# A change to a kernel

A Trainium2 kernel in raw Bass. Each change is traced through the code before it is run; then its result is given, and at the end why.

## The inputs

From the reference program:

~~~python
kernel_name = 'mk_gnn_preln_d4_gnn_r16_3ef119'
~~~

The reference program's inputs, by name, type and shape:

~~~text
x: float32 [6250, 128]
src: int32 [100000]
dst: int32 [100000]
edge_attr_32: float32 [100000, 32]
edge_attr_32_n2: float32 [100000, 32]
edge_attr_64: float32 [100000, 64]
edge_attr_64_n2: float32 [100000, 64]
edge_type_16: int32 [100000]
edge_weight: float32 [100000]
L0_gnn_eps: float32 [1]
L1_gnn_W_node: float32 [128, 128]
L1_gnn_b_node: float32 [128]
L1_gnn_conv_weight: float32 [3, 128, 128]
L1_gnn_w_ih: float32 [384, 128]
L1_gnn_w_hh: float32 [384, 128]
L1_gnn_b_ih: float32 [384]
L1_gnn_b_hh: float32 [384]
L2_gnn_weight: float32 [8, 128, 128]
L2_gnn_comp: float32 [16, 8]
L2_gnn_attn_w1: float32 [320, 128]
L2_gnn_attn_b1: float32 [128]
L2_gnn_attn_w2: float32 [128, 1]
L2_gnn_attn_b2: float32 [1]
L2_gnn_update: float32 [128, 128]
L3_gnn_W: float32 [128, 128]
L3_gnn_b: float32 [128]
~~~

## The kernel

This version passes the check below. Parts that the changes do not touch are left out, as marked.

~~~python
from contextlib import ExitStack, nullcontext
import concourse.bass as bass
from concourse import mybir
ALU = mybir.AluOpType
ACT = mybir.ActivationFunctionType
AX = mybir.AxisListType
F32 = mybir.dt.float32
BF16 = mybir.dt.bfloat16
I32 = mybir.dt.int32
U32 = mybir.dt.uint32
P = 128
D = 128
N = 6250
E = 100000
GN = 4
NG = -(-N // (P * GN))
NT = NG * GN
NP = NT * P
BLK = -(-N // P)
PAD_NODE = BLK * P - 1
R, B = 16, 8
LAYERS = 3
# ... lines 23 to 25 left out
BANK = 512
LN_EPS = 1e-5
TB = 112
NB = 7
ET = TB * NB
EP = ET * P
FULL = E // P
REST = E - FULL * P
# ... lines 34 to 43 stand in the diff
EW_N = E // EW_P
# ... lines 45 to 51 stand in the diff
C_MAX = (TB * P + (CH - 1) * BLK) // CH
T3_TB, T3_NB = 99, 8
T3 = T3_TB * T3_NB
S3 = T3 + BLK - 1
FULL3 = S3 // RD
ASIDE = T3 * KC
B4 = 4
HALF = NRD // 2
CHUNKS = NB * KC
PASS_L0, PASS_L1, PASS_L2, PASS_L3 = 0, 1, 1 + LAYERS, 2 + LAYERS
PASS_PLACE = PASS_L1
# ... lines 63 to 69 stand in the diff
def tile_at(step):
# ... lines 71 to 77 stand in the diff
        def sb(name, shape, dt=F32):
            return ctx.enter_context(nc.sbuf_tensor(name, shape, dt))
        def sem(name):
            return ctx.enter_context(nc.semaphore(name))
        def dram(name, shape, dt=F32):
            return nc.dram_tensor(name, shape, dt, kind="Internal").ap()
# ... lines 84 to 97 stand in the diff
        ident = sb("ident", [P, P])
        before = sb("before", [P, P])
        before_b = sb("before_b", [P, P], BF16)
# ... lines 101 to 107 stand in the diff
        tcol3 = sb("tcol3", [T3_TB, T3_NB])
        thr3 = sb("thr3", [T3_TB, T3_NB])
        X = sb("X", [P, NT, D])
        HNA = sb("HNA", [P, NT, W1])
        HN = HNA[:, :, 0:D]
        HTA = sb("HTA", [P, NT * W1])
        HT = HTA[:, 0:NP]
        acc3 = HTA[:, :].rearrange("p (t c) -> p t c", c=W1)
        HG = sb("HG", [P, GN, D])
        HS = sb("HS", [P, GN, D])
        gate = sb("gate", [P, T3_NB * SW // 2])
# ... lines 119 to 124 left out
        nbias = sb("nbias", [P, NT])
# ... lines 126 to 151 stand in the diff
        rows0 = 4 * EW_C * DE + EW_N
        rows = HTA[0:TB, rows0:rows0 + 2 * NB * P].rearrange("p (k b c) -> p k b c", k=2, b=NB)
# ... lines 154 to 182 stand in the diff
        pre_w = gate[0:BLK, 3 * BANK:3 * BANK + NB * P].rearrange("s (b c) -> s b c", b=NB)
        hi_f = gate[:, 0:ET]
# ... lines 185 to 190 left out
        rel3 = hs_t
        ix_d = ix_src
        b3_i = w_l[:, :].bitcast(I32)
        key3 = sb("key3", [T3_TB, T3_NB])
# ... lines 195 to 206 left out
        L3_rows = big[:, 0:SC * P].rearrange("p (c x) -> p c x", c=SC)
        bounds_w = big[0:BLK, SC * P:(SC + 2) * P].rearrange("s (k c) -> s k c", k=2)
        bb3 = gate[:, 0:S3]
        of_b3 = gate[0:BLK, S3:2 * S3]
        own3 = gate[:, S3:2 * S3]
        end3 = gate[:, 2 * S3:3 * S3]
# ... lines 213 to 218 stand in the diff
        b_hh = sb("b_hh", [P, 3])
# ... lines 220 to 232 left out
        ab2 = sb("ab2", [R, 1])
# ... lines 234 to 240 stand in the diff
        s_iota = sem("s_iota")
# ... lines 242 to 247 left out
        s_tabc = sem("s_tabc")
        s_x = [sem(f"s_x{k}") for k in range(XC)]
        s_w = sem("s_w")
        s_rdy = sem("s_rdy")
        s_tr = sem("s_tr")
# ... lines 253 to 258 stand in the diff
        s_ews = sem("s_ews")
        s_qst = sem("s_qst")
        s_qld = [sem("s_qld0"), sem("s_qld1")]
        s_qrdy = sem("s_qrdy")
# ... lines 263 to 265 left out
        s_pl = sem("s_pl")
# ... lines 267 to 274 left out
        s_sct = [sem(f"s_sct{q}") for q in range(4)]
# ... lines 276 to 282 left out
        s_g = [sem(f"s_g{u}") for u in range(RD)]
        s_mm = sem("s_mm")
# ... lines 285 to 290 left out
        s_hst = sem("s_hst")
# ... lines 292 to 304 left out
        s_aw = sem("s_aw")
        s_gs = sem("s_gs")
# ... lines 307 to 322 left out
        def stores(phase):
            return b("hst", phase)
# ... lines 325 to 330 left out
        def rounds(eng, r0, r1):
            return nullcontext(r0) if r1 == r0 + 1 else eng.Fori(r0, r1)
        def group(t, g):
# ... lines 334 to 339 stand in the diff
            for c in range(c0, c1):
                t = i * GN + c // 4
                if t < BLK:
# ... lines 343 to 348 stand in the diff
        def _(sp):
            for s in (s_hst, *s_ts):
                sp.sem_inc(s, 16)
            sp.wait_ge(s_pad, 1)
            for k in range(XC - 1):
                at = slice(k * XT, (k + 1) * XT)
# ... lines 355 to 390 left out
                .then_inc(s_zd, 16)
# ... lines 392 to 402 stand in the diff
                at = bass.ds(c * EW_C, EW_C)
                sp.dma_start(za[:, q, 0, :, :], z_dram[:, at, :]).then_inc(s_ewl[q], 16)
                sp.dma_start(za[:, q, 1, :, :], e_dram[:, at, :]).then_inc(s_ewl[q], 16)
# ... lines 406 to 413 left out
            def h_store(phase, src, ready, at):
                with sp.Fori(0, NG) as i:
                    sp.wait_ge(ready, i + at + 1)
# ... lines 417 to 432 stand in the diff
            t_out = t_rows.rearrange("(t p r) d -> p t (r d)", p=P, r=R)
            def table_out(h):
                def step(i):
                    for t in range(i * GN + 2 * h, min(BLK, i * GN + 2 * h + 2)):
                        for e in range(2):
                            sp.wait_ge(s_te[e], 1 + 2 * (t + 1))
                        sp.dma_start(t_out[:, t, :], t_buf[t % 2]).then_inc(s_ts[t % 2], 16)
                return step
            def rows_out(i):
# ... lines 442 to 447 stand in the diff
                sp.wait_ge(s_a6, b("a6", N3) + i + 1)
                sp.dma_start(out_of[:, bass.ds(i * GN, GN), :], HS[:]).then_inc(s_hst, 16)
            sp.wait_ge(s_a6, b("a6", N3) + NG)
# ... lines 451 to 453 left out
        def _(pool):
# ... lines 455 to 470 left out
            nc.gpsimd.iota(thr3[:], [[KC * T3_TB, T3_NB]], base=KC - 1, channel_multiplier=KC,
# ... lines 472 to 482 stand in the diff
                nc.gpsimd.tensor_tensor(rstd[:, at], var_e[:, at], mhalf[:], ALU.pow).then_inc(s_rs, 1)
                pool.wait_ge(s_rs, b("ln", phase) + i + 1)
                nc.gpsimd.tensor_tensor(nbias[:, at], nmean[:, at], rstd[:, at], ALU.mult).then_inc(s_ln, 1)
            placed = [0]
            def scatter(n):
                for c in range(placed[0], min(CHUNKS, placed[0] + n)):
                    v, k = divmod(c, KC)
                    nc.gpsimd.indirect_dma_start(
                        by_src, bass.IndirectOffsetOnAxis(ap=cix[:, c:c + 1], axis=0),
# ... lines 492 to 506 stand in the diff
                deviation(N0, i)
                if i < SC:
                    gather(E_w[:, i, :], ew_flat.rearrange("(t c) -> t c", c=P), tix[:, i:i + 1]).then_inc(s_tg[1], 16)
# ... lines 510 to 516 stand in the diff
                    pool.wait_ge(s_cix, done)
# ... lines 518 to 524 left out
            for c in range(2):
                gather(erps[:, c * D:(c + 1) * D], h_rows, eix_u[:, c:c + 1]).then_inc(s_eg, 16)
# ... lines 527 to 532 stand in the diff
                pool.wait_ge(s_sct[q], 16 * (CHUNKS // 4))
# ... lines 534 to 545 stand in the diff
            def unit():
                units[0] += 1
                pe.wait_ge(s_rdy, units[0])
# ... lines 549 to 567 stand in the diff
            def staircase(k0, k1, tb, nb, steps):
# ... lines 569 to 578 left out
            def by_step(k, of):
                for c in range(SC):
                    last = nc.tensor.transpose(two[:, k, c * P:(c + 1) * P], of(c), ident[:])
                return last
            def by_edge(k, tiles):
                unit()
                for t in range(NB):
                    at = t * TB if t < 4 else BANK + (t - 4) * TB
                    last = nc.tensor.transpose(two[:, k, at:at + TB], tiles[:, t, :], ident[0:TB, 0:TB])
                last.then_inc(s_tr, 1)
            def turn(dst, src, done):
                for j in range(GN):
                    last = nc.tensor.transpose(ps[:, dst, j * P:(j + 1) * P], src(j), ident[:])
                last.then_inc(done, 1)
            def new_h(j):
                return dS[:, j * P:(j + 1) * P]
# ... lines 595 to 607 stand in the diff
                nc.tensor.transpose(ps[:, 5, l * D:(l + 1) * D], ih_raw[:, l, :], ident[:])
                nc.tensor.transpose(ps[:, 6, l * D:(l + 1) * D], hh_raw[:, l, :], ident[:])
            nc.tensor.transpose(ps[:, 7, 0:D], l3_raw, ident[:]).then_inc(s_tr, 1)
# ... lines 611 to 670 left out
            def ordered_half(k, h, i):
                for rr in range(HALF):
                    one_round(k, h * HALF + rr, D, lambda r, u, rr=rr: order(i, rr, u))
            for l in range(LAYERS):
                pe.wait_ge(s_a10, b("a10", G0 + l))
# ... lines 676 to 686 stand in the diff
                added((k + 1) * S)
# ... lines 688 to 743 left out
            for k in range(2):
                mm(two[:, 2 + k, 0:BANK], bounds_w[:, k, :], of_b3[:, 0:BANK])
                last = mm(two[:, 2 + k, BANK:S3], bounds_w[:, k, :], of_b3[:, BANK:S3])
# ... lines 747 to 753 stand in the diff
                pe.wait_ge(s_a7, b("a7", N2) + i)
                for j in range(GN):
                    last = mm(ps[:, 0, j * D:(j + 1) * D], HT[:, bass.ds((i * GN + j) * P, P)], upd[:])
# ... lines 757 to 774 left out
        def _(dve):
# ... lines 776 to 783 left out
                def turn(self, i, steps):
                    self.k, self.at = 0, i * steps
                def leave(self, turns, steps):
                    assert self.k == steps
                    self.base, self.k, self.at = self.base + turns * steps, 0, 0
# ... lines 789 to 793 left out
            def signal(s):
                V.memset(note[:, noted[0]:noted[0] + 1], 0.0).then_inc(s, 1)
                noted[0] += 1
            units = [0]
            def ready(ins):
                ins.then_inc(s_rdy, 1)
            def unit_done():
                units[0] += 1
                dve.wait_ge(s_tr, units[0])
# ... lines 803 to 814 left out
            V.tensor_scalar(ident[:], irow[:], icol[:], None, ALU.is_equal)
# ... lines 816 to 835 stand in the diff
                for j in range(GN):
# ... lines 837 to 849 left out
            for i in range(NG):
                if i * GN % XT == 0:
                    k = min(i * GN // XT, XC - 1)
# ... lines 853 to 867 stand in the diff
            with dve.Fori(0, NG) as i:
                dve.wait_ge(s_hg, b("ln", LN0) + i + 1)
                V.scalar_tensor_tensor(xg3(i), group(HN, i), eps1[:], xg3(i), ALU.mult, ALU.add).then_inc(s_init, 1)
# ... lines 871 to 882 left out
            def one_round(k, r, ahead, acc, n, of, weight, blocks, extra=None, steps=RD):
                _, at_b = nc.values_load_multi_w_load_instructions(
                    blocks[0:1, bass.ds(r * RD, steps)], engines=[mybir.EngineType.DVE],
                    min_val=0, max_val=BLK - 1,
                    skip_runtime_bounds_check_because="a block of the staircase lies in 0 to BLK - 1 by its construction")
                for u in range(steps):
                    s = r * RD + u
                    if u < ahead:
                        build(k, (u + LEAD) % MR, s + LEAD, of, weight)
                    dve.wait_ge(s_mm, k * S + s + 1)
                    dve.wait_ge(s_add, SLOTS + k * S + s)
                    to = acc[:, bass.ds(at_b[u], 1), 0:n].rearrange("p t d -> p (t d)")
                    V.tensor_tensor(to, to, ps[:, u % SLOTS, 0:n], ALU.add).then_inc(s_add, 1)
# ... lines 896 to 905 stand in the diff
                link(V.tensor_reduce(ew_r[:], za[:, q, 0, :, :], AX.X, ALU.add))
                V.tensor_copy(ew_t[:, bass.ds(c * EW_C, EW_C)], ew_r[:]).then_inc(s_ewc, 1)
# ... lines 908 to 918 left out
            gather_pass(PASS_L0, 0, SORT_AT, X, D, rel, w_l, b_i)
# ... lines 920 to 926 stand in the diff
            link(V.tensor_copy(rows[:, 1], rows_i[:, 1]))
# ... lines 928 to 939 stand in the diff
            ready(V.tensor_copy(w3T[:], ps[:, 7, 0:D]))
# ... lines 941 to 959 left out
            def lanes(t, n, m):
                return t.rearrange("s (b c) -> s b c", c=1).broadcast_to((n, t.shape[1], m))
# ... lines 962 to 973 left out
            V.tensor_copy(pre_w, lanes(c_pre[:], BLK, P))
# ... lines 975 to 986 stand in the diff
            dve.wait_ge(s_tg[1], 16 * SC)
# ... lines 988 to 1005 left out
            def place(r, u):
# ... lines 1007 to 1012 left out
                    return
# ... lines 1014 to 1025 stand in the diff
                    V.tensor_copy(pos[:, bass.ds(j * PB, PB)], pos_f[:]).then_inc(s_pos, 1)
            def places(j, q):
                at = bass.ds(j * B4, B4)
# ... lines 1029 to 1032 left out
                def over(t):
                    return t[:, bass.ds(v, 1), :].broadcast_to((P, KC, HB))
# ... lines 1035 to 1048 left out
            for l in range(LAYERS):
# ... lines 1050 to 1067 left out
                else:
                    def order_and_relation(r, u, k=k):
# ... lines 1070 to 1075 stand in the diff
                ph = G0 + l
                def gru_n(i):
# ... lines 1078 to 1123 left out
            ready(V.tensor_scalar(adiag[:], ident[0:R, 0:R], alog[:, 1:2], None, ALU.mult))
# ... lines 1125 to 1144 stand in the diff
            V.memset(G[:, :, D:W1], 1.0)
            lead_in(PASS_L2, rel, None)
# ... lines 1147 to 1159 stand in the diff
            unit_done()
# ... lines 1161 to 1163 left out
            link(V.tensor_scalar(own3, own3, icol[:], None, ALU.is_le))
# ... lines 1165 to 1184 stand in the diff
                dve.wait_ge(s_a3, b("a3", N2) + i + 1)
                for j in range(GN):
                    at = bass.ds(i * GN + j, 1)
                    ins = V.scalar_tensor_tensor(tS[:, j * D:(j + 1) * D], ps[:, 0, j * D:(j + 1) * D],
# ... lines 1189 to 1197 left out
            lead_in(PASS_L3, rel3, None)
            dve.wait_ge(s_zero, 1 + NG * (LAYERS + 1))
            with dve.Fori(0, FULL3) as r:
                one_round(PASS_L3, r, RD, acc3, W1, rel3, None, b3_i)
            one_round(PASS_L3, FULL3, 0, acc3, W1, rel3, None, b3_i, steps=S3 - FULL3 * RD)
            dve.wait_ge(s_add, SLOTS + PASS_L3 * S + S3)
            link(V.tensor_scalar(inv_s[:], acc3[:, :, D], 1.0, None, ALU.max))
            link(V.reciprocal(inv_s[:], inv_s[:]))
            def n3_y(i):
                dve.wait_ge(s_a1, b("a1", N3) + i)
                for j in range(GN):
                    at = bass.ds(i * GN + j, 1)
                    ins = V.scalar_tensor_tensor(HG[:, j, :], acc3[:, at, 0:D].rearrange("p t d -> p (t d)"),
# ... lines 1211 to 1213 left out
            def n3_out(i):
# ... lines 1215 to 1217 left out
                for j in range(GN):
                    ins = V.tensor_tensor(HS[:, j, :], ps[:, 0, j * D:(j + 1) * D], b3[:], ALU.add)
# ... lines 1220 to 1223 left out
        def _(act):
# ... lines 1225 to 1236 left out
            act.dma_start(key_i[0:FULL - (NB - 1) * TB, NB - 1:NB],
                         lasts[(NB - 1) * TB:FULL, P - 1:P], allow_slow_non_contiguous=True).then_inc(s_key, 16)
            def tile_table(to, name):
# ... lines 1240 to 1253 stand in the diff
                    if free:
# ... lines 1255 to 1303 left out
            for l in range(LAYERS):
# ... lines 1305 to 1342 left out
                else:
                    unrolled([(0, copy_in(ph)), (4, table_odd(0)), (0, gates_rz), (4, table_odd(1)), (0, gate_n),
# ... lines 1345 to 1355 stand in the diff
                A.copy(HTA[:, lo:hi], zf[:, 0:1].broadcast_to((P, hi - lo))).then_inc(s_zero, 1)
# ... lines 1357 to 1378 left out
~~~

## The check

Each version is built for the chip and then run in the instruction-level simulator with its race detector on. The run must end, and the outputs must be finite and agree with the reference within bounds. A version can fail by a data race, a semaphore race, a deadlock, NaN or inf, wrong values, a read of memory that it has not written, or a refusal by the build. The simulator fills memory that was never written with NaN and refuses most reads of bytes that still belong to an earlier tile. The race detector takes semaphore waits and drains, with what follows from them, as order. Queue order serves between TensorE's matmuls and transposes, except in the row-tile case below; on another engine it does not order a compute instruction's write after an earlier compute instruction's read, whatever the distance. It also counts as data races, when nothing orders them, two engines on one PSUM bank and 32-partition quadrant, reads included; two matmuls from different row tiles of one tiling mode into one bank and quadrant; and two Pool instructions in which different Q7 cores both read or both write the same 16 partitions, the cores being counted from each operand's start partition. A wait on an engine's compute instruction covers its earlier compute instructions. Most reads of SBUF or PSUM bytes last written under another tensor's name are refused, padding included.

## Change 1, to the kernel above

~~~diff
--- before.py
+++ after.py
@@ -34,10 +34,14 @@
 S = ET + BLK - 1
 RD = 32
 NRD = S // RD
+RING = 64
+FEED = ET // RD
+ROW_B, ROW_SLOT = 0, 32
+QA = 16
 SC = 7
 SW = SC * P
-LEAD = 8
-MR = 16
+LEAD = 4
+MR = 8
 SLOTS = 4
 W1 = D + 1
 EW_P, EW_C = 125, 16
@@ -45,7 +49,6 @@
 EW_CHUNKS = EW_N // EW_C
 PB = 8
 PLACES = ET // PB
-QB = 16
 CH = 4
 KC = P // CH
 HB = BLK + 1
@@ -63,7 +66,7 @@
 PASS_ORDER = {PASS_L1 + 1: (0, 4), PASS_L1 + 2: (4, NB)}
 SORT_AT = 1
 PLACE_AT = 1
-KEY3_AT, LIST3_AT = 8, 14
+KEY3_AT, LIST3_AT, LAST_AHEAD = 8, 14, 22
 XT, XC = 3 * GN, 4
 LN0, N0, G0, G1, G2, N2, N3 = range(7)
 SCT = {G0: 0, G1: 5, G2: 13}
@@ -71,7 +74,7 @@
     t = step * 2 * TB // (HALF * RD)
     return t if (step + 1) * 2 * TB // (HALF * RD) > t else None
 def gnn_kernel(nc, a, out):
-    assert S == NRD * RD
+    assert S == NRD * RD and BLK + 8 <= RING <= BLK + RD and RING & RING - 1 == 0
     assert NB * C_MAX <= ASIDE and C_MAX <= P * KC and T3 * KC + NB * P * KC < 1 << 17
     assert NRD % 2 == 0 and T3_TB <= P
     with ExitStack() as ctx:
@@ -84,14 +87,13 @@
         h_rows = dram("h_rows", (NP, D))
         t_rows = dram("t_rows", (BLK * P * R, D))
         tab_i = dram("tab_i", (ET, 3 * P), I32)
-        tab_w = dram("tab_w", (ET, P))
+        tab_d = dram("tab_d", (ET, 2 * P), I32)
         ew_flat = dram("ew_flat", (EP,))
         q_flat = dram("q_flat", (ET * BLK,))
         by_src = dram("by_src", (ASIDE + NB * P * KC, CH))
         ps = ctx.enter_context(nc.psum_tensor("ps", [P, 8, BANK], F32))
         two = ps[:, :, :].rearrange("p (k b) c -> p k (b c)", b=2)
         irow = sb("irow", [P, P])
-        irow_b = sb("irow_b", [P, P], BF16)
         srow = sb("srow", [P, SW])
         tcol = sb("tcol", [P, NB])
         icol = sb("icol", [P, 1])
@@ -101,7 +103,6 @@
         ones = sb("ones", [P, P])
         ones_b = sb("ones_b", [P, P], BF16)
         zf = sb("zf", [P, P])
-        cst = sb("cst", [2, 3, P], I32)
         before4 = sb("before4", [BLK, HB])
         ccol = sb("ccol", [P, KC])
         aside = sb("aside", [P, NB])
@@ -126,26 +127,24 @@
         mhalf = sb("mhalf", [P, GN])
         inv_s = sb("inv_s", [P, NT])
         big = sb("big", [P, R * D])
-        G = sb("G", [P, RD, W1])
+        G = sb("G", [P, RING, W1])
         M = sb("M", [P, MR, P])
         g_flat = G[:, :, :].rearrange("p u c -> p (u c)")
-        m_flat = M[:, :, :].rearrange("p u c -> p (u c)")
+        cst = g_flat[0:2, 0:3 * P].bitcast(I32).rearrange("p (k c) -> p k c", k=3)
         rel = sb("rel", [P, S])
-        ix_src = sb("ix_src", [P, S3], U32)
-        ix_t = sb("ix_t", [P, S], U32)
+        ix_src = sb("ix_src", [P, T3], U32)
         w_l = sb("w_l", [P, S3])
         b_i = sb("b_i", [P, S], I32)
-        rl = sb("rl", [P, S], BF16)
+        rl = sb("rl", [P, ET], BF16)
         key_i = sb("key_i", [P, NB], I32)
         key_f = sb("key_f", [P, NB])
         tix = sb("tix", [P, SC], U32)
         cmp = gate[:, :].bitcast(BF16).rearrange("p (b s) -> p b s", s=SW)
-        T = HTA[:, 0:SC * 3 * P].rearrange("p (c x) -> p c x", c=SC)
+        T = HTA[:, 0:SC * 2 * P].rearrange("p (c x) -> p c x", c=SC)
         T_i = T.bitcast(I32)
-        T_w = gate[:, 0:SC * P].rearrange("p (c x) -> p c x", c=SC)
         E_w = gate[:, BANK:BANK + SC * P].rearrange("p (c x) -> p c x", c=SC)
-        bb = m_flat[:, 0:S]
-        src_s = m_flat[:, S:2 * S]
+        bb = g_flat[:, RD * W1:RD * W1 + S]
+        tau = g_flat[:, RD * W1 + S:RD * W1 + 2 * S]
         za = HTA[0:EW_P, 0:4 * EW_C * DE].rearrange("p (q k c d) -> p q k c d", q=2, k=2, d=DE)
         ew_t = HTA[0:EW_P, 4 * EW_C * DE:4 * EW_C * DE + EW_N]
         ew_r = sb("ew_r", [EW_P, EW_C])
@@ -154,29 +153,33 @@
         rows_i = rows.bitcast(I32)
         hs_row = gate[0:TB, 0:NB * P].rearrange("p (b c) -> p b c", b=NB)
         hs_i = hs_row.bitcast(I32)
+        src_row = gate[0:TB, 2 * NB * P:3 * NB * P].rearrange("p (b c) -> p b c", b=NB)
+        rl_row = src_row
+        rl_i = rl_row.bitcast(I32)
+        src_f = gate[:, 3 * NB * P:3 * NB * P + ET]
         hs_eq = gate[0:TB, NB * P:NB * P + NB * P // 2].bitcast(BF16).rearrange("p (b c) -> p b c", b=NB)
         hs_t = sb("hs_t", [P, S3])
-        pk = sb("pk", [P, S])
+        pk = sb("pk", [P, ET])
         pos = sb("pos", [P, ET], I32)
+        ix_t = pos[:].bitcast(U32)
         cnt = sb("cnt", [TB, 2 * NRD, NB])
-        Q = sb("Q", [TB, NB, BLK])
+        Q = gate[0:TB, 5 * BANK:5 * BANK + NB * BLK].rearrange("p (b h) -> p b h", b=NB)
         c_i = sb("c_i", [BLK, NB], I32)
         c_f = sb("c_f", [BLK, NB])
         c_all = sb("c_all", [BLK, 1])
         c_rest = sb("c_rest", [BLK, NB])
         c_pre = sb("c_pre", [BLK, NB])
         starts = sb("starts", [P, NB, HB])
-        shift = sb("shift", [P, NB, HB])
+        shift = gate[:, 6 * BANK:6 * BANK + NB * HB].rearrange("p (b h) -> p b h", b=NB)
         jump = sb("jump", [P, NB, HB])
         first3 = sb("first3", [P, BLK])
         bounds = sb("bounds", [BLK, 2])
         cix = sb("cix", [P, CHUNKS], U32)
         chunks = sb("chunks", [P, NB, P])
-        sorting = sb("sorting", [P, QB * BLK * 2 + PB * BLK + PB * BLK * 2])
-        Qb = sorting[:, 0:2 * QB * BLK].rearrange("p (q c) -> p q c", q=2)
-        pq = sorting[:, 2 * QB * BLK:(2 * QB + 2 * PB) * BLK].rearrange("p (q c) -> p q c", q=2)
-        oh = sorting[:, (2 * QB + 2 * PB) * BLK:(2 * QB + 3 * PB) * BLK].bitcast(BF16) \
-            .rearrange("p (q c) -> p q c", q=2)
+        sorting = sb("sorting", [P, 4 * B4 * P])
+        Qb = sorting[:, 0:2 * PB * BLK].rearrange("p (q c) -> p q c", q=2)
+        pq = sorting[:, 2 * PB * BLK:4 * PB * BLK].rearrange("p (q c) -> p q c", q=2)
+        oh = sorting[:, 4 * PB * BLK:5 * PB * BLK].bitcast(BF16).rearrange("p (q c) -> p q c", q=2)
         pos_f = sb("pos_f", [P, PB])
         wide = big[0:BLK, 0:2 * NB * P].rearrange("s (k b c) -> s k b c", k=2, b=NB)
         all_w = big[0:BLK, 2 * NB * P:2 * NB * P + P]
@@ -213,6 +216,7 @@
         pk3 = gate[:, 2 * S3:3 * S3].bitcast(I32)
         low3 = gate[:, 3 * S3:4 * S3].bitcast(I32)
         low3_f = gate[:, 2 * S3:3 * S3]
+        tau3 = gate[:, 3 * S3:4 * S3]
         hhT = sb("hhT", [P, 3 * D])
         wc = sb("wc", [P, LAYERS, 3 * D])
         b_ih = sb("b_ih", [P, 3])
@@ -234,7 +238,9 @@
         ahid = tS[0:R, 0:2 * D].rearrange("p (k d) -> p k d", k=2)
         alog = sb("alog", [R, 2])
         a_l = pk
-        by_rel = sorting[:, 0:RD * R].rearrange("p (s r) -> p s r", r=R)
+        by_rel = sorting[:, 0:QA * R].rearrange("p (s r) -> p s r", r=R)
+        rows3 = sorting[0:T3_TB, QA * R:QA * R + T3_NB * P].rearrange("p (b c) -> p b c", b=T3_NB)
+        ix3_i = gate[:, 0:T3].bitcast(I32)
         adiag = sb("adiag", [R, R])
         alpha = sb("alpha", [P, R])
         note = sb("note", [P, 16])
@@ -253,6 +259,8 @@
         s_tix = sem("s_tix")
         s_tg = [sem("s_tg0"), sem("s_tg1"), sem("s_tg2")]
         s_list = sem("s_list")
+        s_ix = sem("s_ix")
+        s_rows3 = sem("s_rows3")
         s_rows = sem("s_rows")
         s_ewl = [sem("s_ewl0"), sem("s_ewl1")]
         s_ewc = sem("s_ewc")
@@ -334,6 +342,8 @@
             return t[:, bass.ds(g * GN, GN), :]
         def feat(g):
             return HT[:, bass.ds(g * GN * P, GN * P)]
+        def uses(u):
+            return -(-(ET - u) // RD)
         def bank(k, n=GN * P):
             return ps[:, k, 0:n]
         def table_parts(i, c0, c1):
@@ -343,6 +353,7 @@
                     yield t, c % 4
         PARTS = ((0, 4), (4, 10), (10, 16))
         N_LOADS = 26
+        TABLES = 14
         block = ctx.enter_context(nc.Block())
         rows_of = h_rows.rearrange("(t p) d -> p t d", p=P)
         @block.sync
@@ -392,11 +403,8 @@
             with sp.Fori(0, NG) as i:
                 sp.wait_ge(s_hg, b("ln", LN0) + i + 1)
                 sp.dma_start(rows_of[:, bass.ds(i * GN, GN), :], group(HN, i)).then_inc(s_hst, 16)
-            sp.wait_ge(s_tabc, 16 * 12)
             sp.wait_ge(s_list, 1)
-            for k in range(2):
-                sp.dma_start(rows_i[:, k], tab_i[:, k * P:(k + 1) * P].rearrange("(b p) c -> p b c", p=TB)) \
-                    .then_inc(s_rows, 16)
+            sp.dma_start(rl_i, tab_i[:, 2 * P:3 * P].rearrange("(b p) c -> p b c", p=TB)).then_inc(s_rows, 16)
             z_dram = a["edge_attr_64_n2"].rearrange("(p c) d -> p c d", p=EW_P)
             e_dram = a["edge_attr_64"].rearrange("(p c) d -> p c d", p=EW_P)
             def ew_load(c, q):
@@ -417,16 +425,15 @@
                     sp.dma_start(rows_of[:, bass.ds(i * GN, GN), :], src(i)).then_inc(s_hst, 16)
             h_store(N0, lambda i: HS[:], s_a6, b("a6", N0))
             sp.wait_ge(s_qrdy, 1)
-            sp.dma_start(q_flat.rearrange("(b p h) -> p b h", p=TB, h=BLK), Q[:]).then_inc(s_qst, 16)
+            sp.dma_start(q_flat.rearrange("(b p h) -> p b h", p=TB, h=BLK), Q).then_inc(s_qst, 16)
             sp.wait_ge(s_qst, 16)
-            q_of = q_flat.rearrange("(j c) -> j c", c=QB * BLK)
+            q_of = q_flat.rearrange("(j c) -> j c", c=PB * BLK)
             def q_load(j, q):
-                sp.dma_start(Qb[:, q, :], q_of[bass.ds(j, 1), :].broadcast_to((P, QB * BLK))) \
+                sp.dma_start(Qb[:, q, :], q_of[bass.ds(j, 1), :].broadcast_to((P, PB * BLK))) \
                     .then_inc(s_qld[q], 16)
-            for q in range(2):
-                q_load(q, q)
-            for j in range(2, ET // QB):
-                sp.wait_ge(s_pl, (j - 1) * (QB // PB))
+            for j in range(PLACES):
+                if j >= 2:
+                    sp.wait_ge(s_pl, j - 1)
                 q_load(j, j % 2)
             for l in range(LAYERS - 1):
                 h_store(G0 + l, lambda i: HS[:], s_a6, b("a6", G0 + l))
@@ -442,6 +449,10 @@
                 sp.wait_ge(s_hg, b("ln", G2) + i + 1)
                 sp.dma_start(rows_of[:, i * GN:(i + 1) * GN, :], HG[:]).then_inc(s_hst, 16)
             unrolled([(4, table_out(0)), (2, rows_out), (4, table_out(1))])
+            for q in range(4):
+                sp.wait_ge(s_sct[q], 16 * (CHUNKS // 4))
+            sp.dma_start(rows3, by_src[0:ASIDE].rearrange("(b p c) k -> p b (c k)", b=T3_NB, p=T3_TB)) \
+                .then_inc(s_rows3, 16)
             h_store(N2, lambda i: group(HN, i), s_hg, b("ln", N2))
             out_of = out[0:NN_FULL * P].rearrange("(t p) d -> p t d", p=P)
             with sp.Fori(0, NG - 1) as i:
@@ -472,11 +483,11 @@
                            allow_small_or_imprecise_dtypes=True).then_inc(s_iota, 1)
             def gather(to, table, ix):
                 return nc.gpsimd.indirect_dma_start(to, None, table, bass.IndirectOffsetOnAxis(ap=ix, axis=0))
-            def gather_pass(k, s0, s1, table, ix):
-                for s in range(s0, s1):
-                    if s % 4 == 0 and k * S + s + 4 - RD > 0:
-                        pool.wait_ge(s_mm, k * S + s + 4 - RD)
-                    gather(G[:, s % RD, 0:D], table, ix[:, s:s + 1]).then_inc(s_g[s % RD], 16)
+            def gather_pass(k, t0, t1, table, ix):
+                for t in range(t0, t1):
+                    if t % 4 == 0 and t + 3 >= RING:
+                        pool.wait_ge(s_mm, k * S + t + 3 - RING + BLK)
+                    gather(G[:, t % RING, 0:D], table, ix[:, t:t + 1]).then_inc(s_g[t % RD], 16)
             def deviation(phase, i):
                 at = slice(i * GN, (i + 1) * GN)
                 pool.wait_ge(s_var, b("ln", phase) + i + 1)
@@ -492,15 +503,16 @@
                         chunks[:, v, k * CH:(k + 1) * CH], None).then_inc(s_sct[c % 4], 16)
                 placed[0] = min(CHUNKS, placed[0] + n)
             pool.wait_ge(s_tix, 1)
-            pool.wait_ge(s_tabc, 16 * 12)
+            pool.wait_ge(s_tabc, 16 * TABLES)
             for i in range(NG):
                 if i < SC:
-                    gather(T_i[:, i, :], tab_i, tix[:, i:i + 1]).then_inc(s_tg[0], 16)
-                    gather(T_w[:, i, :], tab_w, tix[:, i:i + 1]).then_inc(s_tg[0], 16)
+                    gather(T_i[:, i, :], tab_d, tix[:, i:i + 1]).then_inc(s_tg[0], 16)
                 deviation(LN0, i)
+            pool.wait_ge(s_ix, 1)
+            pool.wait_ge(s_hst, 16 * stores(N0))
+            gather_pass(PASS_L0, 0, RD // 2, h_rows, ix_src)
             pool.wait_ge(s_list, 1)
-            pool.wait_ge(s_hst, 16 * stores(N0))
-            gather_pass(PASS_L0, 0, S, h_rows, ix_src)
+            gather_pass(PASS_L0, RD // 2, ET, h_rows, ix_src)
             pool.wait_ge(s_ews, 32)
             pool.wait_ge(s_cnt, 1)
             for i in range(NG):
@@ -510,7 +522,7 @@
             for l in range(LAYERS):
                 ph = G0 + l
                 pool.wait_ge(s_hst, 16 * stores(ph))
-                gather_pass(PASS_L1 + l, 0, S, h_rows, ix_src)
+                gather_pass(PASS_L1 + l, 0, ET, h_rows, ix_src)
                 if PASS_L1 + l in PASS_ORDER:
                     done = PASS_ORDER[PASS_L1 + l][1]
                     pool.wait_ge(s_zd, 16)
@@ -527,6 +539,7 @@
             scatter(CHUNKS)
             for q in range(2):
                 pool.wait_ge(s_ts[q], 16 * (1 + (BLK + 1 - q) // 2))
+            pool.wait_ge(s_ix, 2)
             gather_pass(PASS_L2, 0, LIST3_AT * RD - RD, t_rows, ix_t)
             pool.wait_ge(s_tix, 2)
             for q in range(4):
@@ -534,12 +547,12 @@
             for c in range(SC):
                 gather(L3_rows[:, c, :], by_src[0:ASIDE].rearrange("(t c) k -> t (c k)", c=KC),
                        tix[:, c:c + 1]).then_inc(s_tg[2], 16)
-            gather_pass(PASS_L2, LIST3_AT * RD - RD, S, t_rows, ix_t)
+            gather_pass(PASS_L2, LIST3_AT * RD - RD, ET, t_rows, ix_t)
             for i in range(NG):
                 deviation(N2, i)
-            pool.wait_ge(s_list, 2)
+            pool.wait_ge(s_ix, 3)
             pool.wait_ge(s_hst, 16 * stores(N3))
-            gather_pass(PASS_L3, 0, S3, h_rows, ix_d)
+            gather_pass(PASS_L3, 0, T3, h_rows, ix_d)
         @block.tensor
         def _(pe):
             units = [0]
@@ -549,19 +562,29 @@
             def mm(dst, lhsT, rhs, start=True, stop=True):
                 return nc.tensor.matmul(dst, lhsT, rhs, start=start, stop=stop, skip_group_check=True)
             def one_round(k, r, n, extra=None, steps=RD):
+                slots = b_i if k != PASS_L3 else b3_i
+                tiles = ET if k != PASS_L3 else T3
+                _, at_g = nc.values_load_multi_w_load_instructions(
+                    slots[ROW_SLOT:ROW_SLOT + 1, bass.ds(r * RD, steps)], engines=[mybir.EngineType.PE],
+                    min_val=0, max_val=RING - 1,
+                    skip_runtime_bounds_check_because="a slot is a tile's number modulo RING")
                 for u in range(steps):
                     s = r * RD + u
-                    if k == PASS_L2:
-                        pe.wait_ge(s_gs, s + 1)
-                    else:
-                        pe.wait_ge(s_g[u], 16 * (k * NRD + r + 1))
+                    if not (isinstance(s, int) and s >= tiles):
+                        if k == PASS_L2:
+                            pe.wait_ge(s_gs, s + 1)
+                        else:
+                            pe.wait_ge(s_g[u], 16 * (k * uses(u) + r + 1))
                     pe.wait_ge(s_add, k * S + s + 1)
                     pe.wait_ge(s_m, k * S + s + 1)
-                    mm(ps[:, u % SLOTS, 0:n], M[:, u % MR, :], G[:, u, 0:n]).then_inc(s_mm, 1)
+                    rows_u = G[:, bass.ds(at_g[u], 1), 0:n].rearrange("p t d -> p (t d)")
+                    mm(ps[:, u % SLOTS, 0:n], M[:, u % MR, :], rows_u).then_inc(s_mm, 1)
                     if extra:
                         extra(r, u)
             def gather_pass(k, r0, r1, n, extra=None):
-                with rounds(pe, r0, r1) as r:
+                with rounds(pe, r0, min(r1, FEED)) as r:
+                    one_round(k, r, n, extra)
+                for r in range(max(r0, FEED), r1):
                     one_round(k, r, n, extra)
             def added(steps):
                 pe.wait_ge(s_add, SLOTS + steps)
@@ -595,13 +618,15 @@
             for s in (s_a1, s_a3, s_a5, s_a9, s_pm):
                 pe.sem_inc(s, 1)
             staircase(0, 4, TB, NB, S)
+            by_edge(2, src_row)
             unit()
-            for k in range(3):
+            for k in range(2):
                 last = by_step(k, lambda c: T[:, c, k * P:(k + 1) * P])
-            by_step(3, lambda c: T_w[:, c, :]).then_inc(s_tr, 1)
+            last.then_inc(s_tr, 1)
             gather_pass(PASS_L0, 0, SORT_AT, D)
             by_edge(2, rows[:, 0])
             by_edge(3, hs_row)
+            by_edge(2, rl_row)
             unit()
             for l in range(LAYERS):
                 nc.tensor.transpose(ps[:, 4, l * D:(l + 1) * D], conv_raw[:, l, :], ident[:])
@@ -676,11 +701,10 @@
                 k = PASS_L1 + l
                 if k == PASS_PLACE:
                     gather_pass(k, 0, PLACE_AT, D)
-                    gather_pass(k, PLACE_AT, NRD - 1, D, place)
-                    gather_pass(k, NRD - 1, NRD, D, place)
+                    gather_pass(k, PLACE_AT, NRD, D, place)
                 elif k == PASS_L1 + 1:
-                    with pe.Fori(0, 2) as i:
-                        ordered_half(k, i, i)
+                    for h in range(2):
+                        ordered_half(k, h, h)
                 else:
                     for h in range(2):
                         ordered_half(k, h, 2 + h)
@@ -747,7 +771,11 @@
             last.then_inc(s_tr, 1)
             gather_pass(PASS_L2, KEY3_AT, LIST3_AT, W1)
             unit()
-            by_step(2, lambda c: L3_rows[:, c, :]).then_inc(s_tr, 1)
+            by_step(2, lambda c: L3_rows[:, c, :])
+            for t in range(T3_NB):
+                at = t * T3_TB if t < 5 else BANK + (t - 5) * T3_TB
+                last = nc.tensor.transpose(two[:, 3, at:at + T3_TB], rows3[:, t, :], ident[0:T3_TB, 0:T3_TB])
+            last.then_inc(s_tr, 1)
             gather_pass(PASS_L2, LIST3_AT, NRD, W1)
             added((PASS_L2 + 1) * S)
             def n2_mm(i):
@@ -816,20 +844,25 @@
             V.tensor_scalar(before[:], irow[:], icol[:], None, ALU.is_gt)
             V.tensor_scalar(before_b[:], irow[:], icol[:], None, ALU.is_gt)
             V.tensor_scalar(before4[:], irow[0:BLK, 0:HB], icol[0:BLK, :], 4.0, ALU.is_gt, ALU.mult)
-            link(V.tensor_copy(irow_b[:], irow[:]))
-            def steps_of(key, tb, nb, steps, k0, k1, to_b, to_bb):
+            link(V.memset(note[:], 0.0))
+            def steps_of(key, tb, nb, steps, k0, k1, to_b, to_bb, tau):
                 for t in range(nb):
                     ins = V.tensor_scalar(cmp[0:tb, t, :], srow[0:tb, :], key[0:tb, t:t + 1], None, ALU.is_gt)
                 ready(ins)
                 unit_done()
                 V.tensor_scalar(tix[:], ps[:, k1, 0:SC], float(tb * nb - 1), None, ALU.min).then_inc(s_tix, 1)
                 link(V.scalar_tensor_tensor(to_bb, two[:, k0, 0:steps], -1.0, srow[:, 0:steps], ALU.mult, ALU.add))
-                link(V.tensor_copy(to_b, to_bb))
+                V.tensor_copy(to_b[ROW_B:ROW_B + 32, :], to_bb[ROW_B:ROW_B + 32, :])
+                at = slice(ROW_SLOT, ROW_SLOT + 32)
+                link(V.scalar_tensor_tensor(tau[at, 0:steps], to_bb[at, :], -1.0, srow[at, 0:steps],
+                                            ALU.mult, ALU.add))
+                link(V.tensor_copy(to_b[at, :], tau[at, 0:steps]))
+                link(V.tensor_single_scalar(to_b[at, :], to_b[at, :], RING - 1, ALU.bitwise_and))
             dve.wait_ge(s_key, 32)
             link(V.tensor_single_scalar(key_i[0:TB, :], key_i[0:TB, :], 7, ALU.logical_shift_right))
             link(V.tensor_copy(key_f[0:TB, :], key_i[0:TB, :]))
             link(V.tensor_tensor(key_f[0:TB, :], key_f[0:TB, :], tcol[0:TB, :], ALU.add))
-            steps_of(key_f, TB, NB, S, 0, 4, b_i[:], bb)
+            steps_of(key_f, TB, NB, S, 0, 4, b_i, bb, tau)
             def norm_step(ph, i):
                 norm.turn(i, 2)
                 dve.sem_inc(s_hold[1], 1)
@@ -853,15 +886,17 @@
                     dve.wait_ge(s_x[k], 16 if k < XC - 1 else 32)
                 norm_step(LN0, i)
             norm.leave(NG, 2)
-            dve.wait_ge(s_tg[0], 16 * 2 * SC)
-            ready(V.tensor_copy(T, T_i))
+            dve.wait_ge(s_rows, 32)
+            ready(V.tensor_copy(src_row, rows_i[:, 1]))
+            unit_done()
+            V.tensor_copy(ix_src[:, 0:4 * TB], two[:, 2, 0:4 * TB])
+            link(V.tensor_copy(ix_src[:, 4 * TB:ET], two[:, 2, BANK:BANK + ET - 4 * TB]))
+            signal(s_ix)
+            dve.wait_ge(s_tg[0], 16 * SC)
+            ready(V.tensor_copy(T[:, :, 0:P], T_i[:, :, 0:P]))
             unit_done()
             V.scalar_tensor_tensor(rel[:], bb, -float(P), two[:, 0, 0:S], ALU.mult, ALU.add)
-            link(V.tensor_copy(src_s, two[:, 1, 0:S]))
-            V.tensor_copy(ix_src[:, 0:S], src_s)
-            V.scalar_tensor_tensor(ix_t[:], src_s, float(R), two[:, 2, 0:S], ALU.mult, ALU.add)
-            V.tensor_copy(rl[:], two[:, 2, 0:S])
-            link(V.tensor_copy(w_l[:, 0:S], two[:, 3, 0:S]))
+            link(V.tensor_copy(w_l[:, 0:S], two[:, 1, 0:S]))
             signal(s_list)
             dve.wait_ge(s_w, 16 * N_LOADS)
             link(V.tensor_scalar(eps1[:], eps_c[:], 1.0, None, ALU.add))
@@ -896,10 +931,10 @@
                     if extra:
                         extra(r, u)
             def gather_pass(k, r0, r1, acc, n, of, weight, blocks, extra=None):
-                with rounds(dve, r0, min(r1, NRD - 1)) as r:
+                with rounds(dve, r0, min(r1, FEED)) as r:
                     one_round(k, r, RD, acc, n, of, weight, blocks, extra)
-                if r1 == NRD:
-                    one_round(k, NRD - 1, RD - LEAD, acc, n, of, weight, blocks, extra)
+                for r in range(max(r0, FEED), r1):
+                    one_round(k, r, RD if r < NRD - 1 else RD - LEAD, acc, n, of, weight, blocks, extra)
             def ew_chunk(c, q, turn):
                 dve.wait_ge(s_ewl[q], 32 * (turn + 1))
                 link(V.tensor_tensor(za[:, q, 0, :, :], za[:, q, 0, :, :], za[:, q, 1, :, :], ALU.mult))
@@ -920,7 +955,7 @@
             def from_pair(to, k):
                 V.tensor_copy(to[:, 0:4 * TB], two[:, k, 0:4 * TB])
                 return V.tensor_copy(to[:, 4 * TB:ET], two[:, k, BANK:BANK + ET - 4 * TB])
-            dve.wait_ge(s_rows, 32)
+            dve.wait_ge(s_rows, 48)
             link(V.tensor_single_scalar(hs_i, rows_i[:, 1], 7, ALU.logical_shift_right))
             link(V.tensor_scalar(rows_i[:, 1], rows_i[:, 1], P - 1, P, ALU.bitwise_and, ALU.bitwise_or))
             V.tensor_copy(rows[:, 0], rows_i[:, 0])
@@ -928,12 +963,15 @@
             ready(V.scalar_tensor_tensor(rows[:, 0], rows[:, 0], 2.0 * P, rows[:, 1], ALU.mult, ALU.add))
             link(V.tensor_copy(hs_row, hs_i))
             signal(s_rdy)
+            link(V.tensor_copy(rl_row, rl_i))
             unit_done()
-            from_pair(pk, 2)
-            unit_done()
-            link(from_pair(hs_t, 3))
+            link(from_pair(pk, 2))
             signal(s_rdy)
             unit_done()
+            from_pair(hs_t, 3)
+            unit_done()
+            link(from_pair(rl, 2))
+            signal(s_rdy)
             V.tensor_copy(convT, ps[:, 4, 0:3 * D].rearrange("p (l d) -> p l d", l=LAYERS))
             V.tensor_copy(ihT, ps[:, 5, 0:3 * D])
             V.tensor_copy(hhT[:], ps[:, 6, 0:3 * D])
@@ -975,12 +1013,12 @@
             link(V.tensor_copy(all_w, c_all[:].broadcast_to((BLK, P))))
             signal(s_rdy)
             unit_done()
-            V.tensor_copy(Q[:], ps[0:TB, 7, 0:NB * BLK].rearrange("p (b h) -> p b h", b=NB)).then_inc(s_qrdy, 1)
+            V.tensor_copy(Q, ps[0:TB, 7, 0:NB * BLK].rearrange("p (b h) -> p b h", b=NB)).then_inc(s_qrdy, 1)
             V.tensor_copy(starts[:], ps[:, 6, 0:NB * HB].rearrange("p (b h) -> p b h", b=NB))
             V.tensor_copy(first3[:], ps[:, 4, 0:BLK])
             V.tensor_copy(bounds[:, 0:1], ps[0:BLK, 4, BLK:HB])
             V.tensor_tensor(bounds[:, 1:2], c_all[:], ps[0:BLK, 4, BLK:HB], ALU.add)
-            link(V.tensor_copy(shift[:], ps[:, 5, 0:NB * HB].rearrange("p (b h) -> p b h", b=NB)))
+            link(V.tensor_copy(shift, ps[:, 5, 0:NB * HB].rearrange("p (b h) -> p b h", b=NB)))
             V.tensor_copy(jump[:, :, 0:1], shift[:, :, 0:1])
             V.tensor_tensor(jump[:, :, 1:BLK], shift[:, :, 1:BLK], shift[:, :, 0:BLK - 1], ALU.subtract)
             link(V.tensor_tensor(jump[:, :, BLK], aside[:], shift[:, :, BLK - 1], ALU.subtract))
@@ -1014,12 +1052,11 @@
                 if u % PB == 0:
                     one_hots(j, v)
                 if u % PB == 6:
-                    q, half = v // 2, v % 2
+                    half = v % 2
                     at = pq[:, half, :]
                     dve.wait_ge(s_rk, j + 1)
-                    dve.wait_ge(s_qld[q], 16 * (i + 1))
-                    V.tensor_tensor(at, ps[:, 4 + half, 0:PB * BLK],
-                                    Qb[:, q, half * PB * BLK:(half + 1) * PB * BLK], ALU.add).then_inc(s_pl, 1)
+                    dve.wait_ge(s_qld[half], 16 * (i * (RD // PB // 2) + v // 2 + 1))
+                    V.tensor_tensor(at, ps[:, 4 + half, 0:PB * BLK], Qb[:, half, :], ALU.add).then_inc(s_pl, 1)
                     dve.wait_ge(s_pl, j + 1)
                     link(V.tensor_tensor(at, at, oh[:, half, :], ALU.mult))
                     link(V.tensor_reduce(pos_f[:], at.rearrange("p (k c) -> p k c", k=PB), AX.X, ALU.add))
@@ -1070,6 +1107,10 @@
                         order(PASS_ORDER[k][0] // 2 + r // HALF, r % HALF, u)
                         if k == PASS_L1 + 2:
                             relation(r, u)
+                            if r == FEED and u == 0:
+                                link(V.tensor_copy(src_f, ix_src[:, 0:ET]))
+                                link(V.scalar_tensor_tensor(ix_t, src_f, float(R), rl[:], ALU.mult, ALU.add))
+                                signal(s_ix)
                     for r in range(NRD):
                         one_round(k, r, RD if r < NRD - 1 else RD - LEAD, *args, order_and_relation)
                     link.leave(1, link.k)
@@ -1125,20 +1166,22 @@
             unit_done()
             link(V.tensor_copy(alpha[:], ps[:, 4, 64:64 + R]))
             link.leave(1, link.k)
-            def attention(r):
-                at = bass.ds(r * RD, RD)
+            def attention(q):
+                at = bass.ds(q * QA, QA)
                 def over(t):
-                    return t.rearrange("p (s r) -> p s r", s=1).broadcast_to((P, RD, R))
+                    return t.rearrange("p (s r) -> p s r", s=1).broadcast_to((P, QA, R))
                 link(V.tensor_tensor(by_rel, lanes(rl[:, at], P, R), over(srow[:, 0:R]), ALU.is_equal))
                 link(V.tensor_tensor(by_rel, by_rel, over(alpha[:]), ALU.mult))
                 V.tensor_reduce(a_l[:, at], by_rel, AX.X, ALU.add).then_inc(s_aw, 1)
             def attention_ahead(r0):
                 def extra(r, u):
-                    if u == 8 and not (isinstance(r, int) and r + 1 >= NRD):
-                        link.turn(r - r0, 2)
-                        attention(r + 1)
+                    if u % QA == 8:
+                        if u < QA:
+                            link.turn(r - r0, 4)
+                        attention(2 * r + 4 + u // QA)
                 return extra
-            attention(0)
+            for q in range(4):
+                attention(q)
             link.leave(1, link.k)
             for q in range(2):
                 dve.wait_ge(s_ts[q], 16 * (1 + (BLK + 1 - q) // 2))
@@ -1147,13 +1190,13 @@
             dve.wait_ge(s_zero, 1 + NG * LAYERS)
             args = (HNA, W1, rel, None, b_i)
             gather_pass(PASS_L2, 0, KEY3_AT, *args, attention_ahead(0))
-            link.leave(KEY3_AT, 2)
+            link.leave(KEY3_AT, 4)
             link(V.tensor_tensor(under, first3[0:T3_TB, 1:BLK].rearrange("p (t h) -> p t h", t=1)
                                  .broadcast_to((T3_TB, T3_NB, BLK - 1)),
                                  lanes(thr3[:], T3_TB, BLK - 1), ALU.is_le))
             link(V.tensor_reduce(key3[:], under, AX.X, ALU.add))
             link(V.tensor_tensor(key3[:], key3[:], tcol3[:], ALU.add))
-            steps_of(key3, T3_TB, T3_NB, S3, 2, 6, b3_i, bb3)
+            steps_of(key3, T3_TB, T3_NB, S3, 2, 6, b3_i, bb3, tau3)
             V.tensor_scalar(of_b3, bb3[0:BLK, :], icol[0:BLK, :], None, ALU.is_equal)
             link(V.tensor_scalar(bounds_w, lanes(bounds[:], BLK, P), float(CH), None, ALU.mult))
             signal(s_rdy)
@@ -1165,20 +1208,29 @@
             link(V.scalar_tensor_tensor(own3, end3, icol[:], own3, ALU.is_gt, ALU.mult))
             link.leave(1, link.k)
             gather_pass(PASS_L2, KEY3_AT, LIST3_AT, *args, attention_ahead(KEY3_AT))
-            link.leave(LIST3_AT - KEY3_AT, 2)
+            link.leave(LIST3_AT - KEY3_AT, 4)
             dve.wait_ge(s_tg[2], 16 * SC)
+            dve.wait_ge(s_rows3, 16)
             signal(s_rdy)
             unit_done()
             link(V.tensor_copy(pk3, two[:, 2, 0:S3]))
             link(V.tensor_single_scalar(low3, pk3, 2 * P - 1, ALU.bitwise_and))
-            link(V.tensor_single_scalar(ix_d[:].bitcast(I32), pk3, 8, ALU.logical_shift_right))
             link(V.tensor_copy(low3_f, low3))
             link(V.tensor_tensor(low3_f, low3_f, own3, ALU.mult))
-            link(V.tensor_scalar(rel3[:], low3_f, float(P), None, ALU.subtract))
-            signal(s_list)
+            V.tensor_scalar(rel3[:], low3_f, float(P), None, ALU.subtract)
+            V.tensor_copy(ix3_i[:, 0:5 * T3_TB], two[:, 3, 0:5 * T3_TB])
+            link(V.tensor_copy(ix3_i[:, 5 * T3_TB:T3], two[:, 3, BANK:BANK + 3 * T3_TB]))
+            link(V.tensor_single_scalar(ix_d[:].bitcast(I32), ix3_i, 8, ALU.logical_shift_right))
+            signal(s_ix)
             link.leave(1, link.k)
-            gather_pass(PASS_L2, LIST3_AT, NRD, *args, attention_ahead(LIST3_AT))
-            link.leave(NRD - 1 - LIST3_AT, 2)
+            gather_pass(PASS_L2, LIST3_AT, LAST_AHEAD, *args, attention_ahead(LIST3_AT))
+            link.leave(LAST_AHEAD - LIST3_AT, 4)
+            def last_attention(r, u):
+                if u == 8 and 2 * (r + 2) < ET // QA:
+                    attention(2 * (r + 2))
+            for r in range(LAST_AHEAD, NRD):
+                one_round(PASS_L2, r, RD if r < NRD - 1 else RD - LEAD, *args, last_attention)
+            link.leave(1, link.k)
             dve.wait_ge(s_add, SLOTS + (PASS_L2 + 1) * S)
             def n2_x(i):
                 first.turn(i, 2)
@@ -1240,14 +1292,20 @@
                 act.dma_start(to[0:FULL, :], a[name][0:FULL * P].rearrange("(t c) -> t c", c=P)).then_inc(s_tabc, 16)
                 act.dma_start(to[FULL:FULL + 1, 0:REST],
                              a[name][FULL * P:E].rearrange("(t c) -> t c", t=1)).then_inc(s_tabc, 16)
+            tile_table(tab_d[:, 0:P], "dst")
+            tile_table(tab_d[:, P:2 * P].bitcast(F32), "edge_weight")
+            act.dma_start(tab_d[FULL:FULL + 1, :].rearrange("t (k c) -> t k c", k=2)[:, :, REST:P],
+                         cst[0:1, 1:3, 0:P - REST]).then_inc(s_tabc, 16)
+            act.dma_start(tab_d[FULL + 1:ET, :], cst[:, 1:3, :].rearrange("t k c -> t (k c)")).then_inc(s_tabc, 16)
             for k, name in enumerate(("dst", "src", "edge_type_16")):
                 tile_table(tab_i[:, k * P:(k + 1) * P], name)
-            tile_table(tab_w, "edge_weight")
             act.dma_start(tab_i[FULL:FULL + 1, :].rearrange("t (k c) -> t k c", k=3)[:, :, REST:P],
                          cst[0:1, :, 0:P - REST]).then_inc(s_tabc, 16)
             act.dma_start(tab_i[FULL + 1:ET, :], cst[:, :, :].rearrange("t k c -> t (k c)")).then_inc(s_tabc, 16)
-            act.dma_start(tab_w[FULL:FULL + 1, REST:P], zf[0:1, 0:P - REST]).then_inc(s_tabc, 16)
-            act.dma_start(tab_w[FULL + 1:ET, :], zf[0:ET - FULL - 1, :]).then_inc(s_tabc, 16)
+            act.wait_ge(s_tabc, 16 * TABLES)
+            for k in range(2):
+                act.dma_start(rows_i[:, k], tab_i[:, k * P:(k + 1) * P].rearrange("(b p) c -> p b c", p=TB)) \
+                    .then_inc(s_rows, 16)
             def normalise(ph, dst, free=None):
                 def step(i):
                     hold(s_ln, b("ln", ph) + i + 1)
@@ -1345,11 +1403,15 @@
                               (2, normalise(G2, into_hg, hg_used)), (3, next_copy), (4, table_odd(2))])
             act.wait_ge(s_att, 1)
             A.activation(alog[:, 1:2], alog[:, 0:1], ACT.Sigmoid, bias=ab2[:]).then_inc(s_att, 1)
-            with act.Fori(0, NRD) as r:
-                act.wait_ge(s_aw, r + 1)
-                for u in range(RD):
-                    act.wait_ge(s_g[u], 16 * (PASS_L2 * NRD + r + 1))
-                    A.mul(G[:, u, 0:D], G[:, u, 0:D], a_l[:, bass.ds(r * RD + u, 1)]).then_inc(s_gs, 1)
+            def attend(i, n):
+                for u in range(n):
+                    if u % QA == 0:
+                        act.wait_ge(s_aw, i * (RING // QA) + u // QA + 1)
+                    act.wait_ge(s_g[u % RD], 16 * (PASS_L2 * uses(u % RD) + i * (RING // RD) + u // RD + 1))
+                    A.mul(G[:, u, 0:D], G[:, u, 0:D], a_l[:, bass.ds(i * RING + u, 1)]).then_inc(s_gs, 1)
+            with act.Fori(0, ET // RING) as i:
+                attend(i, RING)
+            attend(ET // RING, ET % RING)
             def clean3(i):
                 lo, hi = i * GN * W1, (i + 1) * GN * W1
                 act.wait_ge(s_a3, b("a3", N2) + min(NG, i + 2))
~~~

### Trace

1. The diff in order.
- Constants: RING=64, FEED=24, QA=16. LEAD goes 8→4 and MR 16→8. LAST_AHEAD=22 is new and QB is gone.
- DRAM: tab_w is replaced by tab_d.
- SBUF: irow_b is removed. G grows to 64 slots, M shrinks to 8. cst, bb and tau lie in G. ix_t lies on pos. src_row/rl_row, src_f, Q and shift lie in gate. rows3 and by_rel lie in a smaller sorting.
- Semaphores s_ix and s_rows3 are new; s_tabc is awaited at 16*14.
- Sync: row loads, q loads and a rows3 load change. Pool gathers tiles, not steps. PE reads a slot register per step.
- DVE: steps_of writes slot rows, the s_ix signals are added, attention is in sixteens, and the round loops are split at FEED.
- ACT: table loads, row loads and the attend loop change.

2. Numbers: BLK=49, ET=784, S=832, NRD=26. T3=792, S3=840, FULL3=26, so the last pass is 26 rounds of 32 (steps 0 to 831) and a short round of 8 (832 to 839). The assert needs 57<=64<=81 and holds.

3. Can a gather overwrite a slot still in use? Pool waits `s_mm >= k*S + t + 3 - RING + BLK` on every fourth t from t=64. At t=64 that is 52 matmuls. The group overwrites tiles 0 to 3, and tile 3 is last read at step 3+48=51, the 52nd matmul. At t=780 the wait is 768, against tile 719 last read at step 767. The counts fit.

4. Can that wait starve PE? PE at step s waits for tile s, and the gather needs at most s-12 matmuls. No cycle. On s_g, uses(u) is 25 for u<16 and 24 above, which matches 784 tiles. In L3 at r=24, u=16 the wait is 16*(5*24+25), reached by tile 784 of 792.

5. Are cst, bb and tau overwritten early? cst takes columns 0 to 383 of G, slots 0 to 2. Pool waits all 14 table DMAs before its gathers. Counting them: five tile_table calls give 10 and four fills give 14. bb and tau take columns 4128 to 5791, slots 32 to 44. Tiles 16 onward wait s_list, signalled after rel has read bb; the early 16 tiles end at column 2063. Closed.

6. Does PE load b_i before it is written? The load precedes the waits in one_round, but PE has already waited for the src_row unit, and DVE raises it after the linked writes. For b3_i the units after steps_of serve likewise. The slot row starts at partition 32, and its inputs tau, to_bb and srow start there too.

7. Attention: four calls up front give q=0 to 3. Rounds 0 to 21 give 2r+4 and 2r+5, up to 47. Round 22 gives q=48 and round 23 is refused by `2 * (r + 2) < ET // QA` (50<49 is false). That is 49 signals of s_aw. ACT's highest wait is 12*4+0+1=49. Equal.

8. rows3 occupies columns 256 to 1279 of sorting's 2048, beside by_rel at 0 to 255. Its load waits for all four s_sct, hence after the placing that used sorting, and DVE waits s_rows3 before PE transposes it. Closed. q loads: j=0 and j=1 go at once, later ones wait s_pl j-1. DVE waits 16*(2i+v//2+1) on each parity; at j=4 (i=1, v=0) that is 48, the third load of parity 0. Correct.

9. M with LEAD=4 and MR=8. Step s uses M[s%8], and DVE builds s+4 into `(u + LEAD) % MR`. Step s+4 replaces step s-4, whose matmul DVE has already awaited at step s-4. No overwrite. In the ordinary passes, round 25 gets `RD - LEAD` = 28, so the builds are lead-in 4 + 800 + 28 = 832 = S. This also fixes that lead_in, whose body is left out, builds LEAD steps, since main-loop builds begin at s+LEAD with s=0.

10. Does the last pass build all 840? Its DVE lines are untouched: `with dve.Fori(0, FULL3) as r: one_round(PASS_L3, r, RD, ...)`, then `one_round(PASS_L3, FULL3, 0, ..., steps=S3 - FULL3 * RD)`. In the Fori every u<32 builds s+LEAD. In round 0 that is steps 4 to 35, and in round 25 it is 804 to 835. The short round has ahead=0, so `if u < ahead` never holds and nothing is built in it. The total is 4+832=836. With the old LEAD=8 round 25 reached 839 and ahead=0 was exact; now steps 836 to 839 have no M.

11. What follows on the machine? PE waits `s_m >= k*S + s + 1`. At s=836 in pass 5 that is 4160+837=4997, while the builds leave s_m at 4160+836=4996. L3 is the last pass, so no later build supplies the count. DVE at u=4 of the short round waits `s_mm >= 4160+837`, which PE never reaches. The next DVE line waits s_add for S3 steps and comes later still. Both engines stop. The PE call for L3 is left out, but one_round's wait is printed and DVE needs all eight steps anyway, so the missing lines cannot remove the stop.

12. ix_t on pos: it is written in pass L1+2 at round 24. Ordering there covers three blocks of 112 at 224 tiles per half, so it ends about midway through the second half, near round 19 or 20. The order body is partly left out; no overlap shows in the printed counts. The src_f read of ix_src is compatible with Pool's reads.

13. Weighing: the ring, the aliases and the attention counts close in the printed lines. The missing four builds of the final pass are certain on every schedule, since they come from fixed loop counts. The forecast is a hang at step 836 of the last gather pass, with TensorE waiting on s_m and VectorE on s_mm.

Verdict before the run: it deadlocks (chance of passing: 4 in 100).

### Result

The version failed with a semaphore race.

~~~text
SemaphoreRace: Pool (I-810) increments semaphore 154:s_g0 from 16 to 32 and is not ordered after PE (I-16990)'s wait for it >= 16, which can be met by Pool (I-713) (incremented it to 16) and also by this update: on hardware the wait may pass after either.
~~~

## Trying a fix

The message: Pool I-810 raises s_g0 from 16 to 32 unordered after PE I-16990's wait for 16. Tiles 0 and 32 share `s_g[t % RD]`. Formerly tile 32 waited for `s_mm` 4; with RING=64 the changed `t + 3 >= RING` imposes no `s_mm` wait before tile 64, so both gathers can be in flight. Pool must await tile t-32's count before issuing tile t; its increment then follows the increments counted. This keeps the ring and serves ACT too, whereas 64 semaphores would need two-round loops. Two further faults: steps 10 and 11's missing four builds need a short-round `ahead` of 8-4, and four successive `attention(q)` calls overwrite `by_rel` after an unawaited `tensor_reduce` read, so each needs an `s_aw` wait.

~~~diff
--- before.py
+++ after.py
@@ -488,4 +488,6 @@
                     if t % 4 == 0 and t + 3 >= RING:
                         pool.wait_ge(s_mm, k * S + t + 3 - RING + BLK)
+                    if t >= RD:
+                        pool.wait_ge(s_g[t % RD], 16 * (k * uses(t % RD) + t // RD))
                     gather(G[:, t % RING, 0:D], table, ix[:, t:t + 1]).then_inc(s_g[t % RD], 16)
             def deviation(phase, i):
@@ -1183,4 +1185,5 @@
             for q in range(4):
                 attention(q)
+                dve.wait_ge(s_aw, q + 1)
             link.leave(1, link.k)
             for q in range(2):
@@ -1252,5 +1255,5 @@
             with dve.Fori(0, FULL3) as r:
                 one_round(PASS_L3, r, RD, acc3, W1, rel3, None, b3_i)
-            one_round(PASS_L3, FULL3, 0, acc3, W1, rel3, None, b3_i, steps=S3 - FULL3 * RD)
+            one_round(PASS_L3, FULL3, S3 - FULL3 * RD - LEAD, acc3, W1, rel3, None, b3_i, steps=S3 - FULL3 * RD)
             dve.wait_ge(s_add, SLOTS + PASS_L3 * S + S3)
             link(V.tensor_scalar(inv_s[:], acc3[:, :, D], 1.0, None, ALU.max))
~~~

Each shared gather semaphore now has one DMA in flight, and the Pool wait needs only gathers already issued, so it adds no cycle. The last pass builds 4+832+4=840 steps, and the first attention calls are ordered. The chief risk is the left-out PE call of the last pass: a dynamic loop over all 26 rounds would wait for tiles beyond 791. Left-out readers of the aliased buffers may hide another race, so a pass is somewhat more likely than not. Chance of passing: 60 in 100.

The patched version read memory that it had not written, or went out of bounds.

~~~text
RuntimeError: Attempt to read data for psum tensor ps (id: 1) accessed memory that's partially uninitialized
~~~

### A second try, on top of the first

The run shows the first patch's race gone; a fault that it hid now appears. The message, which prints no line number, reports a read of `ps` partly unwritten. By the printed lines, TensorE's fourth to seventh units are `rows[:, 0]`, `hs_row`, `rl_row` and the weight transposes. VectorE awaits the fourth before `pk`, the fifth before `hs_t` and the sixth before `rl`, then signals the seventh and copies `convT` at once. The change used the old `unit_done()` for `hs_t`. Bank 5 then likely holds only the edge columns 0 to 335 while `ihT` reads 0 to 383, and every later wait is one unit short. One `unit_done()` after that signal restores both. The T3 transposes (495 and 297 columns) match their reads.

~~~diff
--- before.py
+++ after.py
@@ -975,4 +975,5 @@
             link(from_pair(rl, 2))
             signal(s_rdy)
+            unit_done()
             V.tensor_copy(convT, ps[:, 4, 0:3 * D].rearrange("p (l d) -> p l d", l=LAYERS))
             V.tensor_copy(ihT, ps[:, 5, 0:3 * D])
~~~

With the wait back, `convT`, `ihT`, `hhT` and `w3T` are read after unit seven's transposes, and later units pair one to one again. TensorE needs only the signal already given, so no deadlock arises here. The remaining risk lies beyond this point: the left-out TensorE call of the last pass, the untested build count there, and left-out readers of the new aliases. A pass is more likely than not. Chance of passing: 73 in 100.

The patched version passed the check.

The run confirms the three mends together and the added `unit_done()`, but none of the three alone; the patched version was not run on a chip. The patch cures the race, giving up only the issue of tile t before tile t-32 lands. Of "each needs an `s_aw` wait", three are needed: round 0's waits cover the fourth. That `by_rel` hazard rests on `link`'s left-out body, the count of missing builds on `lead_in`'s.

## Why change 1 failed

For a wait for at least a count, an uncounted increment is safe when it is ordered after the wait or after the increments that the wait counted. The replaced code had the first order: `k * S + s + 4 - RD` asks for 4 matmuls at s=32, which prove that PE passed its waits for tiles 0 to 3. The patch supplies the second.

The Trainium skill's DMA page gives the ground. Sixteen engines each add 1, and with two DMAs in flight on one semaphore the later one's early completions can fill the count before the earlier has landed. PE could then multiply a partly stale slot on a chip.

The second fault is one of pairing: each unit of PE needs its own `unit_done()` before DVE reads what that unit wrote.

The trace in hindsight. The counts in steps 3 and 4 are true, but they stop short. Step 3 tested only slot overwrite. Step 4 recounted the totals on `s_g` and never asked who else may meet a wait. The false step is 13, which says that the ring closes in the printed lines and forecasts a hang as the failure. Trying t=32 against `t + 3 >= RING` shows no wait, with `t % RD` already back at 0.

Steps 10 and 11 expect 836 builds against 840, with four for the left-out `lead_in`. That hang would come only in the last pass. The patched version removes it with `S3 - FULL3 * RD - LEAD`; not run alone.

No step counted the units of PE against the calls of `unit_done()`; the run after the first try exposed the missing one.

Step 7 counted `s_aw` only, and did not ask whether the four opening `attention` calls may share one `by_rel`. The patched version waits on `s_aw` after each.

To carry over. When a ring of buffers becomes deeper than the set of DMA semaphores it cycles through, check the first reuse of each semaphore separately from the first reuse of each slot. The second DMA's increment must be ordered after the consumer's wait for the first, or after the first DMA's own full count.
